# Attention phase: projection order, task placement table, prologue and epilogue interleave on all engines

A Trainium2 kernel in raw Bass, reviewed for correctness before it was run.

## The reference

~~~python
import numpy as np
import jax
import jax.numpy as jnp
def _softmax(x, axis=-1):
    return jax.nn.softmax(x, axis=axis)
def _gelu(x):
    return jax.nn.gelu(x, approximate=True)
def _silu(x):
    return jax.nn.silu(x)
def _sigmoid(x):
    return jax.nn.sigmoid(x)
def _layernorm(x, axis=-1, eps=1e-05):
    m = jnp.mean(x, axis=axis, keepdims=True)
    v = jnp.var(x, axis=axis, keepdims=True)
    return (x - m) / jnp.sqrt(v + eps)
def _scatter_add(tgt, idx, src, axis=0):
    return tgt.at[idx].add(src)
def _segment_sum(src, seg, n):
    return jax.ops.segment_sum(src, seg, n)
kernel_name = 'mk_seq_preln_d1_jaxref_r4_6d8ef3'
def setup_inputs(seed: int=0):
    np.random.seed(seed)
    _w = jnp.asarray
    def _L0_attn_setup():
        import jax, jax.numpy as jnp
        import numpy as np
        D_MODEL = 512
        N_QUERY = 4
        N_HEAD = 8
        D_HEAD = D_MODEL // (N_QUERY * N_HEAD)
        D_KV = D_HEAD * N_HEAD
        BATCH, SEQ = (2, 512)
        key = jax.random.key(seed)
        ks = jax.random.split(key, 5)
        w_scale = 1.0 / np.sqrt(D_MODEL).astype(np.float32)
        x = jax.random.normal(ks[0], (BATCH, SEQ, D_MODEL), jnp.float32)
        Wq = jax.random.normal(ks[1], (D_MODEL, D_MODEL), jnp.float32) * w_scale
        Wk = jax.random.normal(ks[2], (D_KV, D_MODEL), jnp.float32) * w_scale
        Wv = jax.random.normal(ks[3], (D_KV, D_MODEL), jnp.float32) * w_scale
        memory = jax.random.normal(ks[4], (D_KV, D_KV), jnp.float32) * 0.02
        memory_norm = jnp.ones((D_KV, 1), jnp.float32)
        memory_weight = jnp.ones((1,), jnp.float32)
        return dict(x=x, Wq=Wq, Wk=Wk, Wv=Wv, memory=memory, memory_norm=memory_norm, memory_weight=memory_weight)
    _L0_attn_in = _L0_attn_setup()
    def _L0_ffn_setup():
        import jax, jax.numpy as jnp
        import numpy as np
        TOP_K = 4
        ROUTED_SCALE = 1.0
        NORM_TOPK = True
        B, S, H = (1, 512, 512)
        E, I = (16, 192)
        IS = 192
        key = jax.random.key(seed)
        ks = jax.random.split(key, 8)
        s = 0.02
        return {'hidden_states': jax.random.normal(ks[0], (B, S, H), jnp.float32), 'router_w': jax.random.normal(ks[1], (E, H), jnp.float32) * s, 'e_bias': jax.random.normal(ks[2], (E,), jnp.float32) * s, 'gate_up_proj': jax.random.normal(ks[3], (E, 2 * I, H), jnp.float32) * s, 'down_proj': jax.random.normal(ks[4], (E, H, I), jnp.float32) * s, 'shared_gate_w': jax.random.normal(ks[5], (IS, H), jnp.float32) * s, 'shared_up_w': jax.random.normal(ks[6], (IS, H), jnp.float32) * s, 'shared_down_w': jax.random.normal(ks[7], (H, IS), jnp.float32) * s}
    _L0_ffn_in = _L0_ffn_setup()
    _d = {'L0_attn_x': _L0_attn_in['x'], 'L0_attn_Wq': _L0_attn_in['Wq'], 'L0_attn_Wk': _L0_attn_in['Wk'], 'L0_attn_Wv': _L0_attn_in['Wv'], 'L0_attn_memory': _L0_attn_in['memory'], 'L0_attn_memory_norm': _L0_attn_in['memory_norm'], 'L0_attn_memory_weight': _L0_attn_in['memory_weight'], 'L0_ffn_router_w': _L0_ffn_in['router_w'], 'L0_ffn_e_bias': _L0_ffn_in['e_bias'], 'L0_ffn_gate_up_proj': _L0_ffn_in['gate_up_proj'], 'L0_ffn_down_proj': _L0_ffn_in['down_proj'], 'L0_ffn_shared_gate_w': _L0_ffn_in['shared_gate_w'], 'L0_ffn_shared_up_w': _L0_ffn_in['shared_up_w'], 'L0_ffn_shared_down_w': _L0_ffn_in['shared_down_w']}
    _x0 = _d['L0_attn_x']
    _d['L0_attn_x'] = jax.random.normal(jax.random.fold_in(jax.random.key(seed), 1), (8, 512, 512), dtype=_x0.dtype)
    del _x0
    return _d
def reference(L0_attn_x, L0_attn_Wq, L0_attn_Wk, L0_attn_Wv, L0_attn_memory, L0_attn_memory_norm, L0_attn_memory_weight, L0_ffn_router_w, L0_ffn_e_bias, L0_ffn_gate_up_proj, L0_ffn_down_proj, L0_ffn_shared_gate_w, L0_ffn_shared_up_w, L0_ffn_shared_down_w):
    def _L0_attn_ref(x, Wq, Wk, Wv, memory, memory_norm, memory_weight):
        import jax, jax.numpy as jnp
        import numpy as np
        D_MODEL = 512
        N_QUERY = 4
        N_HEAD = 8
        D_HEAD = D_MODEL // (N_QUERY * N_HEAD)
        D_KV = D_HEAD * N_HEAD
        BATCH, SEQ = (2, 512)
        b, s, d = x.shape
        q = x @ Wq.T
        k = x @ Wk.T
        v = x @ Wv.T
        qh = q.reshape(b, s, N_QUERY, N_HEAD, D_HEAD)
        kh = k.reshape(b, s, N_HEAD, D_HEAD)
        vh = v.reshape(b, s, N_HEAD, D_HEAD)
        scale = np.float32(1.0 / np.sqrt(np.float32(D_HEAD)))
        scores = jnp.einsum('bsqhd,bthd->bqhst', qh, kh) * scale
        probs = jax.nn.softmax(scores, axis=-1)
        a_dot = jnp.einsum('bqhst,bthd->bsqhd', probs, vh)
        a_dot = a_dot.reshape(b, s, N_QUERY * N_HEAD, D_HEAD)
        sigma_q = jax.nn.elu(q.reshape(b, s, N_QUERY, D_KV))
        a_mem = sigma_q @ memory / (sigma_q @ memory_norm)
        a_mem = a_mem.reshape(b, s, N_QUERY * N_HEAD, D_HEAD)
        w = jax.nn.sigmoid(memory_weight)
        out = a_dot * (1.0 - w) + a_mem * w
        return out.reshape(b, s, D_MODEL)
    def _L0_ffn_ref(hidden_states, router_w, e_bias, gate_up_proj, down_proj, shared_gate_w, shared_up_w, shared_down_w):
        import jax, jax.numpy as jnp
        import numpy as np
        TOP_K = 4
        ROUTED_SCALE = 1.0
        NORM_TOPK = True
        B, S, H = (1, 512, 512)
        E, I = (16, 192)
        IS = 192
        orig_shape = hidden_states.shape
        x = hidden_states.reshape(-1, orig_shape[-1])
        T = x.shape[0]
        scores = jax.nn.sigmoid(x @ router_w.T)
        _, topk_idx = jax.lax.top_k(scores + e_bias[None, :], TOP_K)
        topk_w = jnp.take_along_axis(scores, topk_idx, axis=1)
        if NORM_TOPK:
            topk_w = topk_w / (topk_w.sum(axis=-1, keepdims=True) + 1e-20)
        topk_w = topk_w * ROUTED_SCALE
        combine = jnp.zeros((T, E), x.dtype).at[jnp.arange(T)[:, None], topk_idx].add(topk_w)
        def step(acc, xs):
            gu_w, d_w, c = xs
            gu = x @ gu_w.T
            g, u = jnp.split(gu, 2, axis=1)
            y = jax.nn.silu(g) * u @ d_w.T
            return (acc + c[:, None] * y, None)
        routed, _ = jax.lax.scan(step, jnp.zeros_like(x), (gate_up_proj, down_proj, combine.T))
        shared = jax.nn.silu(x @ shared_gate_w.T) * (x @ shared_up_w.T) @ shared_down_w.T
        return (routed + shared).reshape(orig_shape)
    x = L0_attn_x
    x = x + _L0_attn_ref(_layernorm(x, axis=-1), L0_attn_Wq, L0_attn_Wk, L0_attn_Wv, L0_attn_memory, L0_attn_memory_norm, L0_attn_memory_weight)
    x = x + _L0_ffn_ref(_layernorm(x, axis=-1), L0_ffn_router_w, L0_ffn_e_bias, L0_ffn_gate_up_proj, L0_ffn_down_proj, L0_ffn_shared_gate_w, L0_ffn_shared_up_w, L0_ffn_shared_down_w)
    return x
_drawn_inputs = setup_inputs
def setup_inputs(seed=0):
    import zlib
    import numpy as np
    out = dict(_drawn_inputs(seed))
    spreads = {'L0_attn_memory_norm': (1.0, 0.2)}
    factors = {'L0_ffn_router_w': 4.583,
     'L0_ffn_e_bias': 8.0,
     'L0_ffn_gate_up_proj': 3.954,
     'L0_ffn_down_proj': 3.957,
     'L0_ffn_shared_gate_w': 3.002,
     'L0_ffn_shared_up_w': 2.937,
     'L0_ffn_shared_down_w': 2.939}
    for name, (base, spread) in spreads.items():
        noise = np.random.default_rng([zlib.crc32(name.encode()), seed]).standard_normal(out[name].shape)
        drawn = base * np.exp(spread * noise) if base else spread * noise
        out[name] = jnp.asarray(drawn.astype(out[name].dtype))
    for name, factor in factors.items():
        out[name] = (out[name] * factor).astype(out[name].dtype)
    return out
~~~

## The kernel before

This version passed the check below.

Parts that the change does not touch are left out, as marked.

~~~python
from contextlib import ExitStack
import numpy as np
import concourse.bass as bass
from concourse import mybir
ALU = mybir.AluOpType
ACT = mybir.ActivationFunctionType
F32 = mybir.dt.float32
BF16 = mybir.dt.bfloat16
U32 = mybir.dt.uint32
I32 = mybir.dt.int32
AX_X = mybir.AxisListType.X
P = 128
D = 512
DC = D // P
SEQ = 512
NQ = 4
NH = 8
DH = 16
UT = 256
EPS = 1e-5
E = 16
K = 4
I = 192
IR = I - P
EARLY = 16
PARTS = 3
RW = 529
CW = D
TOK = D + E
ROWS = 6 * DH
MROWS = 2
MEM = 3
SCALE = 1.0 / float(np.sqrt(np.float32(DH)))
# ... lines 34 to 36 left out
def attention(nc, T, io, shared, keep, scratch):
    x, wq, wk, wv, memory, memory_norm, memory_weight, router_w, e_bias = io
    NU = T // UT
    ctx = ExitStack()
    def sb(name, shape, dt=F32):
        return ctx.enter_context(nc.sbuf_tensor(name, shape, dt))
    def sem(name):
        return ctx.enter_context(nc.semaphore(name))
# ... lines 45 to 96 left out
    ps_max = ctx.enter_context(nc.psum_tensor("ps_max", [P, 2, 2, SEQ], F32))
    ps_exp = ctx.enter_context(nc.psum_tensor("ps_exp", [P, 2, SEQ], F32))
    ps_pv = ctx.enter_context(nc.psum_tensor("ps_pv", [P, SEQ], F32))
    ps_misc = ctx.enter_context(nc.psum_tensor("ps_misc", [P, SEQ], F32))
# ... lines 101 to 174 left out
    QK_DMAS = NH * 16
    STAGED = 9 * 16
    ROUTER = 13
    SLOTS = 6
    NB = NU
    PHASES = [(0, None, None, 2), (2, 0, None, 1), (3, 1, None, 2), (5, 3, 0, 1), (6, 4, 1, NU - 7), (NU - 1, NB - 3, NU - 6, 1),
              (None, NB - 2, NU - 5, 1), (None, NB - 1, NU - 4, 1), (None, NB, NU - 3, 1), (None, None, NU - 2, 2)]
    def phases(eng, body, first, last):
        for a0, b0, c0, repeats in PHASES:
            if b0 is None:
                first() if c0 is None else last()
            elif repeats == 1:
                body(a0, b0, c0)
            else:
                with eng.Fori(0, repeats) as r:
                    body(*(None if i is None else r + i for i in (a0, b0, c0)))
    def heads_of(b):
        return [(k, 4 * b + k) for k in range(4)]
    PLACES = 32
    APART_A, APART_C = 26, 10
    MEM_ROUNDS = [[(0, 0), (0, 1), (0, 2)], [(0, 3), (1, 0), (1, 1)], [(1, 2), (1, 3)]]
    def schedule(of_a, of_next, of_c):
        def at(place):
            for table, p in ((of_a, place), (of_next, place - PLACES), (of_c, place)):
                for task in table.get(p, []):
                    task()
        return at
    def next_of(a):
        return None if a is None or (isinstance(a, int) and a == NU - 1) else a + 1
    def ends(tables, apart):
        for p in range(-PLACES, PLACES + apart * (len(tables) - 1)):
            for n, table in enumerate(tables):
                for task in table.get(p - apart * n, []):
                    task()
    def early(table):
        return {p: tasks for p, tasks in table.items() if p < 0}
    def prologue(of_a):
        ends([of_a(0), of_a(1), early(of_a(2))], APART_A)
    def epilogue(of_c):
        ends([of_c(NU - 2), of_c(NU - 1)], APART_C)
    def xn2_of(c):
        return keep["last_rows"] if isinstance(c, int) and c == NU - 1 else xn2
    def runs(g, lo, hi):
        return lo <= g < hi if isinstance(g, int) else True
    NG = 4 * NB
    block = ctx.enter_context(nc.Block())
    @block.sync
    def _(sp):
        def wait(s, n):
            sp.wait_ge(s, n)
            sp.sem_inc(s_spg, 1)
        def store_xm(a):
            wait(s_am, MEM * a + MEM)
            sp.dma_start(XM[bass.ds(a, 1)].rearrange("o t p d -> (o p) t d"), am[:]).then_inc(s_xmst, 16)
        def load_x(a):
            rows = x.rearrange("(u t p) d -> p u t d", p=P, t=2)
            sp.dma_start(x_sb[:, bass.ds(a % 2, 1)], rows[:, bass.ds(a, 1), :, :]).then_inc(s_x, 16)
        def stage_head(b, k, g):
# ... lines 233 to 241 left out
            for to, part in enumerate((0, 0, 0, 1, 1, 2)):
                sp.dma_start(ks[to * DH:(to + 1) * DH, k], kk[part * DH:(part + 1) * DH]).then_inc(s_stage[k], 16)
        def loads(a, b, c):
            if c is not None:
# ... lines 246 to 254 left out
        def next_x(a):
            if next_of(a) is not None:
                if not (isinstance(a, int) and a == 0):
                    wait(s_am, MEM * a)
                load_x(a + 1)
        def store_x2(c):
            wait(s_x2, 2 * c + 2)
            sp.dma_start(X2[bass.ds(c, 1)].rearrange("o t p d -> (o p) t d"), x2[:]).then_inc(s_x2st, 16)
        def store_xn2(c):
            wait(s_xn2, 2 * c + 2)
            sp.dma_start(XN2[bass.ds(c, 1)].rearrange("o t p d -> (o p) t d"), xn2_of(c)[:, :, 0:D]).then_inc(s_x2st, 16)
        def body(a, b, c):
            for k, g in heads_of(b):
                if runs(g, 0, NG):
                    stage_head(b, k, g)
                if k == 0:
                    loads(a, b, c)
                if k == 1:
                    next_x(a)
                if k == 2 and c is not None:
                    store_x2(c)
                    store_xn2(c)
        def first():
            next_x(0)
            next_x(1)
            store_xm(0)
        def last():
# ... lines 282 to 290 left out
        sp.dma_start(gate[:, 0:1], memory_weight.partition_broadcast(P)).then_inc(s_const, 16)
        sp.dma_start(w_sb[:, :, 0:D], wq).then_inc(s_w, 16)
        sp.dma_start(w_sb[:, :, D:D + P], wk).then_inc(s_w, 16)
        sp.dma_start(w_sb[:, :, D + P:], wv).then_inc(s_w, 16)
        sp.dma_start(mem_sb[:, 0:P], memory).then_inc(s_w, 16)
        sp.dma_start(mem_sb[:, P:P + 1], memory_norm).then_inc(s_w, 16)
        sp.dma_start(rw_sb[:], router_w).then_inc(s_eb, 16)
        sp.dma_start(eb_sb[:], e_bias.partition_broadcast(P)).then_inc(s_eb, 16)
# ... lines 299 to 302 left out
        sp.wait_ge(s_ws, 48)
        sp.wait_ge(s_x2st, 32 * NU)
    @block.gpsimd
    def _(pool):
# ... lines 307 to 317 left out
        def clear_sums():
            wait(s_zero, 1)
            wait(s_w, 16 * 5)
            late = SUM[1][EARLY * P:T].rearrange("(t p) d -> p t d", p=P)
            pool.dma_start(late, zero[:, 0:D].unsqueeze(1).to_broadcast([P, T // P - EARLY, D])).then_inc(s_clear, 16)
            for to in range(2):
                pool.dma_start(SUM[to][T:T + P], zero[:, 0:D]).then_inc(s_clear, 16)
        def rstd(u, mv_, rs_, ready, steps, done):
            wait(ready, 2 * u + 2)
            var = mv_[:, :, 1]
# ... lines 328 to 338 left out
        def split(a, chunk):
            wait(s_qf, 3 * a + 2 + chunk)
            if chunk == 0 and not (isinstance(a, int) and a == 0):
                wait(s_qk, QK_DMAS * a)
            of = slice(2, NQ + 1) if chunk == 0 else slice(0, 2)
            copy(parts[:, of, 0], qf[:, of]).then_inc(s_split, 1)
            wait(s_split, 6 * a + 3 * chunk + 1)
            pool.tensor_tensor(rest[:, of], qf[:, of], parts[:, of, 0], ALU.subtract).then_inc(s_split, 1)
            wait(s_split, 6 * a + 3 * chunk + 2)
            copy(parts[:, of, 1], rest[:, of]).then_inc(s_split, 1)
            wait(s_split, 6 * a + 3 * chunk + 3)
            pool.tensor_tensor(parts[:, of, 2], rest[:, of], parts[:, of, 1], ALU.subtract).then_inc(s_parts, 1)
        def store_split(a):
            wait(s_parts, 2 * a + 2)
            for h in range(NH):
                dst = QK[bass.ds(2 * (a // 2) + h // 4, 1), h % 4].rearrange("o q (s d) t -> (o d) (q s) t", d=DH)
                pool.dma_start(dst[:, :, bass.ds((a % 2) * UT, UT)],
                               parts[h * DH:(h + 1) * DH].rearrange("p q s t -> p (q s) t")).then_inc(s_qk, 16)
        def elu(a):
            wait(s_eq, a + 1)
            pool.tensor_scalar(sg[:], sg[:], 1.0, -1.0, ALU.min, ALU.add).then_inc(s_eq1, 1)
# ... lines 360 to 366 left out
        def scatter(c):
            wait(s_slot, c + 1)
            wait(s_xn2, 2 * c + 2)
            for t in range(2):
                for j in range(K):
                    at = slot_now[:, t, j:j + 1]
                    pool.indirect_dma_start(XS, bass.IndirectOffsetOnAxis(ap=at, axis=0), xn2_of(c)[:, t],
                                             None).then_inc(s_sct, 16)
        def of_a(a):
            if a is None:
                return {}
            return {-10: [lambda: rstd(a, mv, rs, s_mv, s_rst, s_rstd)],
                    10: [lambda: split(a, 0)], 16: [lambda: split(a, 1), lambda: elu(a), lambda: store_split(a)]}
        def of_c(c):
            if c is None:
                return {}
            of = {10: [lambda: rstd(c, mv2, rs2, s_mv2, s_rst2, s_rstd2)]}
            if not (isinstance(c, int) and c == NU - 1):
                of[31] = [lambda: scatter(c)]
            return of
        def body(a, b, c):
            at = schedule(of_a(a), of_a(next_of(a)), of_c(c))
            for k, g in heads_of(b):
                for p in range(8):
                    if p == 1 and runs(g, 0, NG):
                        stage_v(b, k, g)
                    at(8 * k + p)
        clear_sums()
        phases(pool, body, lambda: prologue(of_a), lambda: epilogue(of_c))
        pool.wait_ge(s_sct, (NU - 1) * 2 * K * 16)
        pool.wait_ge(s_clear, 16 * 3)
    @block.scalar
    def _(act):
        act.wait_ge(s_const, 16 * 5)
        act.activation(gate[:, 1:2], gate[:, 0:1], ACT.Exp, scale=-1.0).then_inc(s_gate, 1)
        def of_a(a):
            if a is None:
                return {}
            def xnT_out(t):
                act.wait_ge(s_xnTp, 2 * a + t + 1)
                act.activation(xnT[:, :, t * P:(t + 1) * P], ps_misc[:, :].rearrange("p (c t) -> p c t", c=DC),
                               ACT.Copy).then_inc(s_xnT, 1)
            def v_out():
                act.wait_ge(s_proj, 4 * a + 1)
                act.activation(v_all[:, bass.ds(2 * a, 2)], ps_misc[:, 0:UT].rearrange("p (t f) -> p t f", t=2),
                               ACT.Copy, scale=gate[:, 3:4]).then_inc(s_v, 1)
            def q_out(j):
                act.wait_ge(s_proj, 4 * a + (4, 2)[j])
                if j == 1 and not (isinstance(a, int) and a == 0):
                    act.wait_ge(s_parts, 2 * a)
                    act.wait_ge(s_sig, a)
                act.activation(qf[:, 2 * j:2 * j + 2], ps_misc[:, :].rearrange("p (q t) -> p q t", q=2),
                               ACT.Copy).then_inc(s_qf, 1)
            def k_out():
                act.wait_ge(s_proj, 4 * a + 3)
                act.activation(qf[:, NQ], ps_misc[:, 0:UT], ACT.Copy).then_inc(s_qf, 1)
            def exp_q():
                act.wait_ge(s_qf, 3 * a + 3)
                act.activation(sg[:], qf[:, 0:NQ], ACT.Exp).then_inc(s_eq, 1)
            return {-4: [lambda: xnT_out(0)], -2: [lambda: xnT_out(1)], 1: [v_out], 7: [lambda: q_out(1)], 9: [k_out],
                    15: [lambda: q_out(0)], 16: [exp_q]}
        def of_c(c):
            if c is None:
                return {}
            def xn2T_out(t):
                act.wait_ge(s_xn2Tp, 2 * c + t + 1)
                act.activation(xn2T[:, :, t * P:(t + 1) * P], ps_misc[:, :].rearrange("p (c t) -> p c t", c=DC),
                               ACT.Copy).then_inc(s_xn2T, 1)
            def exp_logits():
                act.wait_ge(s_lg, c + 1)
                act.activation(rt[:, 0], ps_misc[:, 0:2 * E].rearrange("p (t e) -> p t e", t=2), ACT.Exp,
                               scale=-1.0).then_inc(s_el, 1)
            return {16: [lambda: xn2T_out(0)], 20: [lambda: xn2T_out(1)], 25: [exp_logits]}
        def body(a, b, c):
            at = schedule(of_a(a), of_a(next_of(a)), of_c(c))
            def exps(g, s, qs_):
                for q in qs_:
                    n = 16 * g + 4 * s + q - 32
                    act.wait_ge(s_sc, n + 1)
                    if q == 0 and not (isinstance(g, int) and g < 3):
                        act.wait_ge(s_pv, 4 * g + s - 11)
                    act.activation(prob[:, s, q], ps_exp[:, q % 2], ACT.Exp, scale=SCALE).then_inc(s_exp, 1)
# ... lines 449 to 459 left out
            def max_rows(g, k):
                act.wait_ge(s_mT, g)
                for part in range(MROWS):
                    act.dma_start(qs[ROWS + part:ROWS + part + 1, (k + 3) % 4].rearrange("p q (s j) -> p (q s) j", j=P),
                                  mT[16 * part:16 * part + 16, (k + 1) % 2]).then_inc(s_mrow[(k + 3) % 4], 16)
            for k, g in heads_of(b):
                for s in range(4):
                    for half_ in range(2):
                        p = 2 * s + half_
                        if runs(g, 2, NG + 2):
                            exps(g, s, (2 * half_, 2 * half_ + 1))
                        if p == 0 and runs(g, 3, NG + 3):
                            oT_out(g)
                        if p == 4 and runs(g, 1, NG + 1):
                            max_rows(g, k)
                        at(8 * k + p)
                        if p == 3 and runs(g, 1, NG + 1):
                            mT_out(g, k)
        phases(act, body, lambda: prologue(of_a), lambda: epilogue(of_c))
    @block.vector
    def _(dve):
        dve.memset(ones[:], 1.0).then_inc(s_cst, 1)
        dve.memset(ks[ROWS:ROWS + 32, :, :], 1.0).then_inc(s_cst, 1)
        dve.memset(cnt[:], 0.0).then_inc(s_cst, 1)
        dve.wait_ge(s_gate, 1)
        dve.tensor_scalar(gate[:, 2:3], gate[:, 1:2], 1.0, None, ALU.add).then_inc(s_gate, 1)
# ... lines 486 to 499 left out
        dve.sem_inc(s_misc, 1)
        dve.wait_ge(s_w, 16 * 5)
        dve.tensor_scalar(mem_sb[:, 0:P], mem_sb[:, 0:P], gate[:, 1:2], None, ALU.mult).then_inc(s_memw, 1)
        def gated(s, n):
# ... lines 504 to 509 left out
        def of_a(a):
            if a is None:
                return {}
            def x_of(t):
                return x_sb[:, bass.ds(a % 2, 1), t].rearrange("p o d -> p (o d)")
            def a_stats(t):
                gated(s_x, 16 * a + 16)
                stats_of(a, t, x_of(t), stats, mv, s_bn, s_mv)
            def a_norm(t):
                dve.wait_ge(s_rstd, a + 1)
                if not (isinstance(a, int) and a == 0):
                    dve.wait_ge(s_xnTp, 2 * a)
                dve.tensor_scalar(xn[:, t], x_of(t), mv[:, t, 0:1], rs[:, 3, t:t + 1], ALU.subtract, ALU.mult).then_inc(s_xn, 1)
            def elu():
                dve.wait_ge(s_eq1, a + 1)
                if not (isinstance(a, int) and a == 0):
                    dve.wait_ge(s_amp, MEM * a)
                dve.tensor_tensor(sig[:], qf[:, 0:NQ], sg[:], ALU.max).then_inc(s_sig, 1)
            def mem_out(n):
                pieces = MEM_ROUNDS[n]
                dve.wait_ge(s_amp, MEM * a + n + 1)
                sums_ = ps_misc[:, 0:len(pieces) * (P + 1)].rearrange("p (i f) -> p i f", f=P + 1)
                dve.reciprocal(rn[:, n % 2, 0:len(pieces)].unsqueeze(2), sums_[:, :, P:P + 1]).then_inc(s_rn, 1)
                dve.wait_ge(s_rn, MEM * a + n + 1)
                if n == 0 and not (isinstance(a, int) and a == 0):
                    dve.wait_ge(s_xmst, 16 * a)
                for i, (t, q) in enumerate(pieces):
                    f = slice(q * P, (q + 1) * P)
                    last = dve.scalar_tensor_tensor(am[:, t, f], sums_[:, i, 0:P], rn[:, n % 2, i:i + 1], x_of(t)[:, f],
                                                    ALU.mult, ALU.add)
                last.then_inc(s_am, 1)
            return {-16: [lambda: a_stats(0)], -14: [lambda: a_stats(1)], -7: [lambda: a_norm(0)], -6: [lambda: a_norm(1)], 20: [elu], 21: [lambda: mem_out(0)], 23: [lambda: mem_out(1)],
                    31: [lambda: mem_out(2)]}
        def of_c(c):
            if c is None:
                return {}
            def c_residual(t):
                dve.wait_ge(s_xml, 16 * c + 16)
                dve.wait_ge(s_o, 8 * (c // 2) + 8)
                if not (isinstance(c, int) and c == 0):
                    dve.wait_ge(s_x2st, 32 * c)
                for hf in range(2):
# ... lines 552 to 556 left out
                last.then_inc(s_x2, 1)
            def c_stats(t):
                gated(s_x2, 2 * c + t + 1)
                stats_of(c, t, x2[:, t], stats2, mv2, s_bn2, s_mv2)
            def c_norm(t):
                if not (isinstance(c, int) and c in (0, NU - 1)):
                    dve.wait_ge(s_sct, 2 * K * 16 * c)
                    dve.wait_ge(s_xn2Tp, 2 * c)
                dve.wait_ge(s_rstd2, c + 1)
                dve.tensor_scalar(xn2_of(c)[:, t, 0:D], x2[:, t], mv2[:, t, 0:1], rs2[:, 3, t:t + 1], ALU.subtract,
                                  ALU.mult).then_inc(s_xn2, 1)
            def link(ins, n):
                ins.then_inc(s_rt, 1)
                gated(s_rt, ROUTER * c + n)
            def router():
                if isinstance(c, int) and c == 0:
                    dve.wait_ge(s_eb, 48)
# ... lines 574 to 576 left out
                link(dve.tensor_tensor(rt[:, 2], rt[:, 1], eb_sb[:, :].unsqueeze(1).to_broadcast([P, 2, E]), ALU.add), 3)
            def best():
                for t in range(2):
                    link(dve.max(top8[:, t], rt[:, 2, t]), 4 + t)
                for t in range(2):
                    link(dve.max_index(idx8[:, t], top8[:, t], rt[:, 2, t]), 6 + t)
            def chosen():
                link(dve.tensor_copy(idxf[:], idx8[:, :, 0:K]), 8)
                link(dve.tensor_tensor(mk[:], iota16[:, 0:E].unsqueeze(1).unsqueeze(1).to_broadcast([P, 2, K, E]),
                                       idxf[:, :, :].unsqueeze(3).to_broadcast([P, 2, K, E]), ALU.is_equal), 9)
                dve.tensor_reduce(mkb[:], mk[:, :, :, :].rearrange("p t k e -> p t e k"), AX_X, ALU.max).then_inc(s_mkb, 1)
            def weights():
                link(dve.tensor_tensor(rt[:, 2], mkb[:], rt[:, 1], ALU.mult), 10)
                link(dve.tensor_reduce(wk4[:, 0, :, 0:1], rt[:, 2], AX_X, ALU.add), 11)
# ... lines 591 to 593 left out
            def link2(ins, n):
                ins.then_inc(s_rt2, 1)
                dve.wait_ge(s_rt2, SLOTS * c + n)
            def ranks_of():
                dve.wait_ge(s_rkp, c + 1)
                ranks = ps_misc[:, 0:3 * E].rearrange("p (t e) -> p t e", e=E)
                link2(dve.tensor_tensor(rk[:, 0], ranks[:, 0:2], cnt[:, 0].unsqueeze(1).to_broadcast([P, 2, E]), ALU.add), 1)
                dve.tensor_tensor(cnt[:, 0], ranks[:, 2], cnt[:, 0], ALU.add).then_inc(s_misc, 1)
            def slots():
                link2(dve.reciprocal(wk4[:, 2, :, 0:1], wk4[:, 1, :, 0:1]), 2)
                link2(dve.tensor_tensor(xn2_of(c)[:, :, CW:CW + E], rt[:, 2], wk4[:, 2, :, 0:1].to_broadcast([P, 2, E]),
                                        ALU.mult), 3)
                link2(dve.tensor_tensor(rk[:, 1], rk[:, 0], ebase[:, :].unsqueeze(1).to_broadcast([P, 2, E]), ALU.add), 4)
                link2(dve.tensor_tensor(mw[:], mk[:], rk[:, 1].unsqueeze(2).to_broadcast([P, 2, K, E]), ALU.mult), 5)
                link2(dve.tensor_reduce(slotf[:], mw[:], AX_X, ALU.add), 6)
                last = isinstance(c, int) and c == NU - 1
                if not (last or isinstance(c, int) and c == 0):
                    dve.wait_ge(s_sct, 2 * K * 16 * c)
                dve.tensor_scalar(xn2_of(c)[:, :, TOK:TOK + 1].bitcast(U32), tokf[:, :].unsqueeze(2), -float(UT), None, ALU.add)
                dve.tensor_copy((keep["last_slots"] if last else slot_now)[:], slotf[:]).then_inc(s_slot, 1)
            return {6: [lambda: c_residual(0)], 7: [lambda: c_residual(1)], 8: [lambda: c_stats(0)], 9: [lambda: c_stats(1)],
                    13: [lambda: c_norm(0)], 14: [lambda: c_norm(1)], 26: [router], 27: [best], 28: [chosen],
                    29: [ranks_of], 30: [weights], 31: [slots]}
        def body(a, b, c):
            at = schedule(of_a(a), of_a(next_of(a)), of_c(c))
            def split_max(g, k):
                dve.wait_ge(s_maxd, 8 * g)
                j = (k + 1) % 2
                if not (isinstance(g, int) and g < 3):
                    dve.wait_ge(s_mTp, g - 2)
                dve.tensor_scalar(mb[:, j, 0], mx[:, j], -1.0, None, ALU.mult).then_inc(s_mh, 1)
                dve.wait_ge(s_mh, g)
# ... lines 626 to 638 left out
                                  rec[:, :].unsqueeze(2).to_broadcast([P, 16, DH]), ALU.mult).then_inc(s_o, 1)
            for k, g in heads_of(b):
                for s in range(4):
                    for half_ in range(2):
                        p = 2 * s + half_
                        if p == 0 and runs(g, 1, NG + 1):
                            split_max(g, k)
                        if runs(g, 0, NG):
                            maxima(g, k, s, half_)
                        if p == 2 and runs(g, 3, NG + 3):
                            o_out(g, k)
                        at(8 * k + p)
        phases(dve, body, lambda: prologue(of_a), lambda: epilogue(of_c))
    @block.tensor
    def _(pe):
        pe.wait_ge(s_const, 16 * 5)
        pe.wait_ge(s_cst, 5)
        last_use = []
        def free_misc():
            for s, n in last_use:
                pe.wait_ge(s, n)
        def set_free(s, n):
            last_use[:] = [(s, n)]
        def transposes(src, t, ready, n, done):
            pe.wait_ge(ready, n)
            for i in range(DC):
                mm = pe.transpose(ps_misc[:, i * P:(i + 1) * P], src[:, t, i * P:(i + 1) * P], identf[:])
            mm.then_inc(done, 1)
        def of_a(a):
            if a is None:
                return {}
            def a_T(t):
                free_misc()
                transposes(xn, t, s_xn, 2 * a + t + 1, s_xnTp)
                set_free(s_xnT, 2 * a + t + 1)
            def a_v():
                free_misc()
                if isinstance(a, int) and a == 0:
                    pe.wait_ge(s_w, 16 * 5)
                pe.wait_ge(s_xnT, 2 * a + 2)
                for t in range(2):
                    for i in range(DC):
                        mm = pe.matmul(ps_misc[:, t * P:(t + 1) * P], xnT[:, i, t * P:(t + 1) * P],
                                       w_sb[:, i, D + P:D + 2 * P], start=(i == 0), stop=(i == DC - 1))
                mm.then_inc(s_proj, 1)
                set_free(s_v, a + 1)
            def a_q(j, part):
                steps = [(q, i) for q in range(2) for i in range(DC)]
                if part == 0:
                    free_misc()
                for q, i in steps[(0, 3, 6)[part]:(3, 6, 8)[part]]:
                    o = (2 * j + q) * P
                    mm = pe.matmul(ps_misc[:, q * UT:(q + 1) * UT], w_sb[:, i, o:o + P], xnT[:, i], start=(i == 0),
                                   stop=(i == DC - 1))
                if part == 2:
                    mm.then_inc(s_proj, 1)
                    set_free(s_qf, 3 * a + (3, 1)[j])
            def a_k():
                free_misc()
                for i in range(DC):
                    mm = pe.matmul(ps_misc[:, 0:UT], w_sb[:, i, D:D + P], xnT[:, i], start=(i == 0), stop=(i == DC - 1))
                mm.then_inc(s_proj, 1)
                set_free(s_qf, 3 * a + 2)
            def a_mem(n):
                free_misc()
                if isinstance(a, int) and a == 0 and n == 0:
                    pe.wait_ge(s_memw, 1)
                pe.wait_ge(s_sig, a + 1)
                for i, (t, q) in enumerate(MEM_ROUNDS[n]):
                    mm = pe.matmul(ps_misc[:, i * (P + 1):(i + 1) * (P + 1)], sig[:, q, t * P:(t + 1) * P], mem_sb[:],
                                   start=True, stop=True)
                mm.then_inc(s_amp, 1)
                set_free(s_am, MEM * a + n + 1)
            return {-4: [lambda: a_T(0)], -2: [lambda: a_T(1)], 1: [a_v], 5: [lambda: a_q(1, 0)], 6: [lambda: a_q(1, 1)],
                    7: [lambda: a_q(1, 2)], 9: [a_k], 13: [lambda: a_q(0, 0)], 14: [lambda: a_q(0, 1)], 15: [lambda: a_q(0, 2)],
                    21: [lambda: a_mem(0)], 23: [lambda: a_mem(1)], 31: [lambda: a_mem(2)]}
        def of_c(c):
            if c is None:
                return {}
            def c_T(t):
                free_misc()
                transposes(xn2_of(c), t, s_xn2, 2 * c + t + 1, s_xn2Tp)
                set_free(s_xn2T, 2 * c + t + 1)
            def c_logits():
                if isinstance(c, int) and c == 0:
                    pe.wait_ge(s_eb, 48)
                free_misc()
                pe.wait_ge(s_xn2T, 2 * c + 2)
                for t in range(2):
                    for i in range(DC):
                        mm = pe.matmul(ps_misc[:, t * E:(t + 1) * E], xn2T[:, i, t * P:(t + 1) * P], rw_sb[:, i],
                                       start=(i == 0), stop=(i == DC - 1))
                mm.then_inc(s_lg, 1)
                set_free(s_el, c + 1)
            def c_rank():
                free_misc()
                pe.wait_ge(s_mkb, c + 1)
                for to, terms in enumerate((((before, 0),), ((before, 1), (ones, 0)), ((ones, 0), (ones, 1)))):
                    for n, (m, t) in enumerate(terms):
                        mm = pe.matmul(ps_misc[:, to * E:(to + 1) * E], m[:], mkb[:, t], start=(n == 0),
                                       stop=(n == len(terms) - 1))
                mm.then_inc(s_rkp, 1)
                set_free(s_misc, c + 2)
            return {16: [lambda: c_T(0)], 20: [lambda: c_T(1)], 25: [c_logits], 29: [c_rank]}
        def body(a, b, c):
            last_use[:] = ([(s_xnT, 2 * a + 2)] if a is not None else [(s_am, MEM * NU)]) + (
                [(s_am, MEM * a)] if a is not None else []) + ([(s_misc, c + 1)] if c is not None else [])
            at = schedule(of_a(a), of_a(next_of(a)), of_c(c))
            def scores_for_max(g, k, s, p):
                if not (isinstance(g, int) and 8 * g + 2 * s + p < 2):
                    pe.wait_ge(s_maxd, 8 * g + 2 * s + p - 1)
                if s == 0 and p == 0:
                    pe.wait_ge(s_stage[k], STAGED * (b + 1))
                for i in range(2):
                    st = 2 * p + i
                    mm = pe.matmul(ps_max[:, p, i], qs[0:ROWS, k, s, st * P:(st + 1) * P], ks[0:ROWS, k], start=True,
                                   stop=True)
                mm.then_inc(s_maxp, 1)
            def scores(g, k, s, qs_):
                kk = (k + 2) % 4
# ... lines 759 to 767 left out
            def pv(g, kk, t, n):
# ... lines 769 to 773 left out
                for q in range(NQ):
                    mm = pe.matmul(ps_pv[32 * q:32 * q + 32, :], vs[:, kk, t], prob[:, t, q], start=(t == 0), stop=(t == 3))
                mm.then_inc(s_pv, 1)
            def max_T(g, k):
                free_misc()
                pe.wait_ge(s_mb, g)
                pe.transpose(misc_b[0:32, 0:P], mb[:, (k + 1) % 2].rearrange("p a n -> p (a n)"), identb[:]).then_inc(s_mTp, 1)
                set_free(s_mT, g)
            def o_T(g):
                free_misc()
                pe.wait_ge(s_oT, g - 2)
                for i in range(4):
                    mm = pe.transpose(ps_misc[:, i * P:(i + 1) * P], oT[:, i * P:(i + 1) * P], identf[:])
                mm.then_inc(s_otp, 1)
                set_free(s_o, g - 2)
            for k, g in heads_of(b):
                for s in range(4):
                    for half_ in range(2):
# ... lines 792 to 796 left out
                        if runs(g, 2, NG + 2):
                            scores(g, k, s, (2 * half_ + 1,))
                        if p == 0 and runs(g, 3, NG + 3):
                            for t in (2, 3):
                                pv(g - 1, (k + 1) % 4, t, 4 * g - 12 + t)
                        if p == 4 and runs(g, 2, NG + 2):
                            for t in (0, 1):
                                pv(g, (k + 2) % 4, t, 4 * g - 8 + t)
                        at(8 * k + p)
                        if p == 2 and runs(g, 3, NG + 3):
                            o_T(g)
                        if p == 3 and runs(g, 1, NG + 1):
                            max_T(g, k)
        def last():
            last_use[:] = [(s_misc, NU - 1)]
            epilogue(of_c)
        phases(pe, body, lambda: prologue(of_a), last)
    ctx.close()
def feed_forward(nc, T, io, keep, scratch, out):
    wts_w, dnr_w = io
    NT = T // P
    NR = NT * K + E
    LATE = NT - EARLY
# ... lines 820 to 822 left out
    W = DC * 2 * I + D
    POOL_PADS = 10
    PIECES = [[(0, slice(0, I))], [(2 * P, slice(0, P)), (I, slice(P, I))]]
    ORDER = [t0 + 2 * n for n in range(LATE // 2) for t0 in (EARLY, 0)]
    ZERO_ROW = sizes(T)[1]
    ctx = ExitStack()
    def sb(name, shape, dt=F32):
        return ctx.enter_context(nc.sbuf_tensor(name, shape, dt))
    def sem(name):
        return ctx.enter_context(nc.semaphore(name))
# ... lines 833 to 859 left out
    ps_x = ctx.enter_context(nc.psum_tensor("ps_x", [P, 2, DC, P], F32))
    ps_gu = ctx.enter_context(nc.psum_tensor("ps_gu", [P, 2, D], F32))
    ps_h = ctx.enter_context(nc.psum_tensor("ps_h", [P, DC, P], F32))
    ps_y = ctx.enter_context(nc.psum_tensor("ps_y", [P, 2, D], F32))
# ... lines 864 to 895 left out
    SHARED, ROUTED = 0, 1
# ... lines 897 to 1086 left out
    def _(dve):
# ... lines 1088 to 1112 left out
        def onehots():
            step(dve.tensor_tensor(onehot[:], jt[:, 1].unsqueeze(2).to_broadcast(bc), iota16[:, :].unsqueeze(1).to_broadcast(bc),
                                   ALU.is_equal))
            step(dve.tensor_tensor(big, onehot[:], small[:, 6].unsqueeze(1).to_broadcast(bc), ALU.mult))
        def tables():
            step(dve.tensor_reduce(jt[:, 3], big, AX_X, ALU.add))
            step(dve.tensor_tensor(jt[:, 3], jt[:, 3], jrow[:, 1], ALU.add))
# ... lines 1120 to 1124 left out
        def hT_out(pair):
            dve.wait_ge(s_hp, pair.h + 1)
            after(dve.wait_ge, s_yp, pair.h)
            dve.tensor_copy(hT[:], ps_h[:, 0:3]).then_inc(s_hT, 1)
        def weights(pair):
            for i in range(2):
                dve.wait_ge(s_x[pair.slot(i)], 16 * pair.q + 16)
# ... lines 1132 to 1190 left out
    def _(pe):
        def transpose_x(pair):
            for i in range(2):
# ... lines 1194 to 1196 left out
                for d in range(DC):
                    mm = pe.transpose(ps_x[:, i, d], xt[:, slot, d * P:(d + 1) * P], identf[:])
                mm.then_inc(s_xp, 1)
        def experts(pair):
            if not pair.exists or pair.kind == SHARED:
                return [None, None]
            return [pe.value_load(tab[0:1, 1, bass.ds(j, 1)], min_val=0, max_val=E - 1) for j in pair.j]
        def of_expert(e, part):
            return wts_sb[:, bass.ds(e, 1), part].rearrange("p o n -> p (o n)")
        def gate_up(pair, i, e):
# ... lines 1207 to 1210 left out
            for d in range(DC):
                w = sgu_sb[:, d] if pair.kind == SHARED else of_expert(e, slice(2 * I * d, 2 * I * (d + 1)))
                mm = pe.matmul(ps_gu[:, i, 0:2 * I], xT[:, i, d], w, start=(d == 0), stop=(d == DC - 1))
            mm.then_inc(s_gu, 1)
        def transpose_h(pair):
            pe.wait_ge(s_h, 2 * pair.h + 2)
# ... lines 1217 to 1220 left out
        def down(pair, es):
# ... lines 1222 to 1228 left out
            for i in range(2):
                half = slice(i * IR, (i + 1) * IR)
                w = sdnr_sb[half] if pair.kind == SHARED else dnr_sb[half, pair.par]
                mm = pe.matmul(ps_y[:, i], hT[half, 2], w, start=False, stop=True)
            mm.then_inc(s_yp, 1)
        def body(before, pair, following, later):
            if is_at(pair, H0):
# ... lines 1236 to 1251 left out
INPUTS = ["wq", "wk", "wv", "memory", "memory_norm", "memory_weight", "router_w", "e_bias"]
def build(nc, T, a, out):
    zero_row = sizes(T)[1]
    NU = T // UT
    def dram(name, shape, dt=F32):
        return nc.dram_tensor(name, shape, dt).ap()
# ... lines 1258 to 1271 left out
def constants(T):
# ... lines 1273 to 1277 left out
    return {
        "c_identf": np.eye(P, dtype=np.float32),
        "c_before": (i[:, None] < i[None, :]).astype(np.float32),
        "c_iota16": np.tile(np.arange(E, dtype=np.float32), (P, 1)),
        "c_iotap": i[:, None].astype(np.float32),
        "c_ebase": np.tile(np.arange(E, dtype=np.float32) * stride, (P, 1)),
        "c_jrow": np.tile(jrow.astype(np.float32), (P, 1, 1)),
    }
def kept(nc, ctx, T):
    def sb(name, shape, dt=F32):
        return ctx.enter_context(nc.sbuf_tensor(name, shape, dt))
# ... lines 1289 to 1292 left out
def kernel(L0_attn_x, L0_attn_Wq, L0_attn_Wk, L0_attn_Wv, L0_attn_memory, L0_attn_memory_norm, L0_attn_memory_weight,
# ... lines 1294 to 1301 left out
    B, S, _ = x.shape
    T = B * S
# ... lines 1304 to 1325 left out
    a = {k: nc.dram_tensor(f"in_{k}", v.shape, mybir.dt.from_np(v.dtype), kind="ExternalInput").ap() for k, v in arrays.items()}
    out = nc.dram_tensor("out", [B, S, D], F32, kind="ExternalOutput").ap()
# ... lines 1328 to 1331 left out
~~~

## The change

The change retimes the software pipeline of the attention phase so that engines wait less on the single shared PSUM bank `ps_misc`. K is projected first and split over two places across the body boundary, V moves behind the second half of Q, and the max transpose swaps places with the output transpose. The norm, router and slot tasks of unit c start earlier and are spread out. The first two units are overlapped piecewise in the prologue, the last two are set 13 places apart, and the next x tile is loaded one head earlier.

~~~diff
--- before.py
+++ after.py
@@ -190,9 +190,9 @@
                     body(*(None if i is None else r + i for i in (a0, b0, c0)))
     def heads_of(b):
         return [(k, 4 * b + k) for k in range(4)]
     PLACES = 32
-    APART_A, APART_C = 26, 10
+    APART_C = 13
     MEM_ROUNDS = [[(0, 0), (0, 1), (0, 2)], [(0, 3), (1, 0), (1, 1)], [(1, 2), (1, 3)]]
     def schedule(of_a, of_next, of_c):
         def at(place):
             for table, p in ((of_a, place), (of_next, place - PLACES), (of_c, place)):
@@ -200,19 +200,20 @@
                     task()
         return at
     def next_of(a):
         return None if a is None or (isinstance(a, int) and a == NU - 1) else a + 1
-    def ends(tables, apart):
-        for p in range(-PLACES, PLACES + apart * (len(tables) - 1)):
-            for n, table in enumerate(tables):
-                for task in table.get(p - apart * n, []):
+    def ends(tables):
+        for p in range(-PLACES, 3 * PLACES):
+            for table, by in tables:
+                for task in table.get(p - by, []):
                     task()
-    def early(table):
-        return {p: tasks for p, tasks in table.items() if p < 0}
+    def part(table, lo, hi):
+        return {p: tasks for p, tasks in table.items() if lo <= p < hi}
     def prologue(of_a):
-        ends([of_a(0), of_a(1), early(of_a(2))], APART_A)
+        ends([(part(of_a(0), -PLACES, 21), 0), (part(of_a(1), -PLACES, 20), 22), (part(of_a(0), 21, PLACES), 17),
+              (part(of_a(1), 20, PLACES), 30), (part(of_a(2), -PLACES, 0), 70)])
     def epilogue(of_c):
-        ends([of_c(NU - 2), of_c(NU - 1)], APART_C)
+        ends([(of_c(NU - 2), 0), (of_c(NU - 1), APART_C)])
     def xn2_of(c):
         return keep["last_rows"] if isinstance(c, int) and c == NU - 1 else xn2
     def runs(g, lo, hi):
         return lo <= g < hi if isinstance(g, int) else True
@@ -268,9 +269,8 @@
                 if runs(g, 0, NG):
                     stage_head(b, k, g)
                 if k == 0:
                     loads(a, b, c)
-                if k == 1:
                     next_x(a)
                 if k == 2 and c is not None:
                     store_x2(c)
                     store_xn2(c)
@@ -379,9 +379,9 @@
                     10: [lambda: split(a, 0)], 16: [lambda: split(a, 1), lambda: elu(a), lambda: store_split(a)]}
         def of_c(c):
             if c is None:
                 return {}
-            of = {10: [lambda: rstd(c, mv2, rs2, s_mv2, s_rst2, s_rstd2)]}
+            of = {8: [lambda: rstd(c, mv2, rs2, s_mv2, s_rst2, s_rstd2)]}
             if not (isinstance(c, int) and c == NU - 1):
                 of[31] = [lambda: scatter(c)]
             return of
         def body(a, b, c):
@@ -406,26 +406,27 @@
                 act.wait_ge(s_xnTp, 2 * a + t + 1)
                 act.activation(xnT[:, :, t * P:(t + 1) * P], ps_misc[:, :].rearrange("p (c t) -> p c t", c=DC),
                                ACT.Copy).then_inc(s_xnT, 1)
             def v_out():
-                act.wait_ge(s_proj, 4 * a + 1)
+                act.wait_ge(s_proj, 4 * a + 3)
                 act.activation(v_all[:, bass.ds(2 * a, 2)], ps_misc[:, 0:UT].rearrange("p (t f) -> p t f", t=2),
                                ACT.Copy, scale=gate[:, 3:4]).then_inc(s_v, 1)
             def q_out(j):
                 act.wait_ge(s_proj, 4 * a + (4, 2)[j])
                 if j == 1 and not (isinstance(a, int) and a == 0):
-                    act.wait_ge(s_parts, 2 * a)
                     act.wait_ge(s_sig, a)
                 act.activation(qf[:, 2 * j:2 * j + 2], ps_misc[:, :].rearrange("p (q t) -> p q t", q=2),
                                ACT.Copy).then_inc(s_qf, 1)
             def k_out():
-                act.wait_ge(s_proj, 4 * a + 3)
+                act.wait_ge(s_proj, 4 * a + 1)
+                if not (isinstance(a, int) and a == 0):
+                    act.wait_ge(s_parts, 2 * a)
                 act.activation(qf[:, NQ], ps_misc[:, 0:UT], ACT.Copy).then_inc(s_qf, 1)
             def exp_q():
                 act.wait_ge(s_qf, 3 * a + 3)
                 act.activation(sg[:], qf[:, 0:NQ], ACT.Exp).then_inc(s_eq, 1)
-            return {-4: [lambda: xnT_out(0)], -2: [lambda: xnT_out(1)], 1: [v_out], 7: [lambda: q_out(1)], 9: [k_out],
-                    15: [lambda: q_out(0)], 16: [exp_q]}
+            return {-4: [lambda: xnT_out(0)], -2: [lambda: xnT_out(1)], 1: [k_out], 7: [lambda: q_out(1)], 9: [v_out],
+                    15: [lambda: q_out(0)], 17: [exp_q]}
         def of_c(c):
             if c is None:
                 return {}
             def xn2T_out(t):
@@ -435,9 +436,9 @@
             def exp_logits():
                 act.wait_ge(s_lg, c + 1)
                 act.activation(rt[:, 0], ps_misc[:, 0:2 * E].rearrange("p (t e) -> p t e", t=2), ACT.Exp,
                                scale=-1.0).then_inc(s_el, 1)
-            return {16: [lambda: xn2T_out(0)], 20: [lambda: xn2T_out(1)], 25: [exp_logits]}
+            return {12: [lambda: xn2T_out(0)], 16: [lambda: xn2T_out(1)], 17: [exp_logits]}
         def body(a, b, c):
             at = schedule(of_a(a), of_a(next_of(a)), of_c(c))
             def exps(g, s, qs_):
                 for q in qs_:
@@ -469,12 +470,12 @@
                         if runs(g, 2, NG + 2):
                             exps(g, s, (2 * half_, 2 * half_ + 1))
                         if p == 0 and runs(g, 3, NG + 3):
                             oT_out(g)
-                        if p == 4 and runs(g, 1, NG + 1):
+                        if p == 3 and runs(g, 1, NG + 1):
                             max_rows(g, k)
                         at(8 * k + p)
-                        if p == 3 and runs(g, 1, NG + 1):
+                        if p == 2 and runs(g, 1, NG + 1):
                             mT_out(g, k)
         phases(act, body, lambda: prologue(of_a), lambda: epilogue(of_c))
     @block.vector
     def _(dve):
@@ -537,10 +538,10 @@
                     f = slice(q * P, (q + 1) * P)
                     last = dve.scalar_tensor_tensor(am[:, t, f], sums_[:, i, 0:P], rn[:, n % 2, i:i + 1], x_of(t)[:, f],
                                                     ALU.mult, ALU.add)
                 last.then_inc(s_am, 1)
-            return {-16: [lambda: a_stats(0)], -14: [lambda: a_stats(1)], -7: [lambda: a_norm(0)], -6: [lambda: a_norm(1)], 20: [elu], 21: [lambda: mem_out(0)], 23: [lambda: mem_out(1)],
-                    31: [lambda: mem_out(2)]}
+            return {-19: [lambda: a_stats(0)], -18: [lambda: a_stats(1)], -7: [lambda: a_norm(0)], -6: [lambda: a_norm(1)],
+                    20: [elu], 21: [lambda: mem_out(0)], 23: [lambda: mem_out(1)], 29: [lambda: mem_out(2)]}
         def of_c(c):
             if c is None:
                 return {}
             def c_residual(t):
@@ -610,11 +611,11 @@
                 if not (last or isinstance(c, int) and c == 0):
                     dve.wait_ge(s_sct, 2 * K * 16 * c)
                 dve.tensor_scalar(xn2_of(c)[:, :, TOK:TOK + 1].bitcast(U32), tokf[:, :].unsqueeze(2), -float(UT), None, ALU.add)
                 dve.tensor_copy((keep["last_slots"] if last else slot_now)[:], slotf[:]).then_inc(s_slot, 1)
-            return {6: [lambda: c_residual(0)], 7: [lambda: c_residual(1)], 8: [lambda: c_stats(0)], 9: [lambda: c_stats(1)],
-                    13: [lambda: c_norm(0)], 14: [lambda: c_norm(1)], 26: [router], 27: [best], 28: [chosen],
-                    29: [ranks_of], 30: [weights], 31: [slots]}
+            return {4: [lambda: c_residual(0)], 5: [lambda: c_residual(1)], 6: [lambda: c_stats(0)], 7: [lambda: c_stats(1)],
+                    10: [lambda: c_norm(0)], 11: [lambda: c_norm(1)], 18: [router], 19: [best], 22: [chosen],
+                    25: [ranks_of], 28: [weights], 30: [slots]}
         def body(a, b, c):
             at = schedule(of_a(a), of_a(next_of(a)), of_c(c))
             def split_max(g, k):
                 dve.wait_ge(s_maxd, 8 * g)
@@ -644,9 +645,9 @@
                         if p == 0 and runs(g, 1, NG + 1):
                             split_max(g, k)
                         if runs(g, 0, NG):
                             maxima(g, k, s, half_)
-                        if p == 2 and runs(g, 3, NG + 3):
+                        if p == 3 and runs(g, 3, NG + 3):
                             o_out(g, k)
                         at(8 * k + p)
         phases(dve, body, lambda: prologue(of_a), lambda: epilogue(of_c))
     @block.tensor
@@ -672,11 +673,8 @@
                 transposes(xn, t, s_xn, 2 * a + t + 1, s_xnTp)
                 set_free(s_xnT, 2 * a + t + 1)
             def a_v():
                 free_misc()
-                if isinstance(a, int) and a == 0:
-                    pe.wait_ge(s_w, 16 * 5)
-                pe.wait_ge(s_xnT, 2 * a + 2)
                 for t in range(2):
                     for i in range(DC):
                         mm = pe.matmul(ps_misc[:, t * P:(t + 1) * P], xnT[:, i, t * P:(t + 1) * P],
                                        w_sb[:, i, D + P:D + 2 * P], start=(i == 0), stop=(i == DC - 1))
@@ -691,15 +689,20 @@
                     mm = pe.matmul(ps_misc[:, q * UT:(q + 1) * UT], w_sb[:, i, o:o + P], xnT[:, i], start=(i == 0),
                                    stop=(i == DC - 1))
                 if part == 2:
                     mm.then_inc(s_proj, 1)
-                    set_free(s_qf, 3 * a + (3, 1)[j])
-            def a_k():
-                free_misc()
-                for i in range(DC):
+                    set_free(s_qf, 3 * a + (3, 2)[j])
+            def a_k(part):
+                if part == 0:
+                    free_misc()
+                    if isinstance(a, int) and a == 0:
+                        pe.wait_ge(s_w, 16 * 5)
+                    pe.wait_ge(s_xnT, 2 * a + 2)
+                for i in (0, 1) if part == 0 else (2, 3):
                     mm = pe.matmul(ps_misc[:, 0:UT], w_sb[:, i, D:D + P], xnT[:, i], start=(i == 0), stop=(i == DC - 1))
-                mm.then_inc(s_proj, 1)
-                set_free(s_qf, 3 * a + 2)
+                if part == 1:
+                    mm.then_inc(s_proj, 1)
+                    set_free(s_qf, 3 * a + 1)
             def a_mem(n):
                 free_misc()
                 if isinstance(a, int) and a == 0 and n == 0:
                     pe.wait_ge(s_memw, 1)
@@ -708,11 +711,12 @@
                     mm = pe.matmul(ps_misc[:, i * (P + 1):(i + 1) * (P + 1)], sig[:, q, t * P:(t + 1) * P], mem_sb[:],
                                    start=True, stop=True)
                 mm.then_inc(s_amp, 1)
                 set_free(s_am, MEM * a + n + 1)
-            return {-4: [lambda: a_T(0)], -2: [lambda: a_T(1)], 1: [a_v], 5: [lambda: a_q(1, 0)], 6: [lambda: a_q(1, 1)],
-                    7: [lambda: a_q(1, 2)], 9: [a_k], 13: [lambda: a_q(0, 0)], 14: [lambda: a_q(0, 1)], 15: [lambda: a_q(0, 2)],
-                    21: [lambda: a_mem(0)], 23: [lambda: a_mem(1)], 31: [lambda: a_mem(2)]}
+            return {-4: [lambda: a_T(0)], -2: [lambda: a_T(1)], -1: [lambda: a_k(0)], 1: [lambda: a_k(1)],
+                    5: [lambda: a_q(1, 0)], 6: [lambda: a_q(1, 1)], 7: [lambda: a_q(1, 2)], 9: [a_v],
+                    13: [lambda: a_q(0, 0)], 14: [lambda: a_q(0, 1)], 15: [lambda: a_q(0, 2)],
+                    21: [lambda: a_mem(0)], 23: [lambda: a_mem(1)], 29: [lambda: a_mem(2)]}
         def of_c(c):
             if c is None:
                 return {}
             def c_T(t):
@@ -738,12 +742,12 @@
                         mm = pe.matmul(ps_misc[:, to * E:(to + 1) * E], m[:], mkb[:, t], start=(n == 0),
                                        stop=(n == len(terms) - 1))
                 mm.then_inc(s_rkp, 1)
                 set_free(s_misc, c + 2)
-            return {16: [lambda: c_T(0)], 20: [lambda: c_T(1)], 25: [c_logits], 29: [c_rank]}
+            return {12: [lambda: c_T(0)], 16: [lambda: c_T(1)], 17: [c_logits], 25: [c_rank]}
         def body(a, b, c):
-            last_use[:] = ([(s_xnT, 2 * a + 2)] if a is not None else [(s_am, MEM * NU)]) + (
-                [(s_am, MEM * a)] if a is not None else []) + ([(s_misc, c + 1)] if c is not None else [])
+            last_use[:] = ([(s_xnT, 2 * a + 2)] if a is not None else []) + [(s_am, MEM * (NU if a is None else a))] + (
+                [(s_misc, c + 1)] if c is not None else [])
             at = schedule(of_a(a), of_a(next_of(a)), of_c(c))
             def scores_for_max(g, k, s, p):
                 if not (isinstance(g, int) and 8 * g + 2 * s + p < 2):
                     pe.wait_ge(s_maxd, 8 * g + 2 * s + p - 1)
@@ -802,12 +806,12 @@
                         if p == 4 and runs(g, 2, NG + 2):
                             for t in (0, 1):
                                 pv(g, (k + 2) % 4, t, 4 * g - 8 + t)
                         at(8 * k + p)
-                        if p == 2 and runs(g, 3, NG + 3):
+                        if p == 2 and runs(g, 1, NG + 1):
+                            max_T(g, k)
+                        if p == 3 and runs(g, 3, NG + 3):
                             o_T(g)
-                        if p == 3 and runs(g, 1, NG + 1):
-                            max_T(g, k)
         def last():
             last_use[:] = [(s_misc, NU - 1)]
             epilogue(of_c)
         phases(pe, body, lambda: prologue(of_a), last)
~~~

## The check

The check is the build for the chip, then a run in the instruction-level simulator with its race detector on. The run must end, and the outputs must be finite and agree with the reference within bounds. The ways it can end:

A. it passes
B. a data race: two accesses to the same memory (SBUF, PSUM or DRAM) that nothing orders, a PSUM bank conflict among them
C. a semaphore race: a wait that different increments can meet, or an increment or clear that is not ordered with a wait and can change what the wait sees
D. deadlock or hang: instructions wait on each other for ever, whether the build finds the cycle, the simulator stops, or the run times out
E. NaN or inf turns up in an output or on the way
F. wrong values: finite, but they differ from the reference by more than the check allows
G. a read of memory that was never written or still holds another tile's data, or an access out of bounds
H. the build refuses the kernel: no space, an operand or instruction that the hardware rules do not allow, or a check of the builder such as low-precision accumulation
I. the chip stops the program with an error

## The review, before the run

Sizes: T = 4096, NU = 16, b = a-2, c = a-5, 32 places per body.

**`ps_misc` on PE, steady body.** The order is now:
- 1 `a_k(1)`, 2 `max_T`, 3 `o_T`, 5-7 `a_q(1)`, 9 `a_v`, 10 `max_T`, 11 `o_T`
- 12 `c_T(0)`, 13-15 `a_q(0)`, 16 `c_T(1)`, 17 logits, 18 `max_T`, 19 `o_T`
- 21 and 23 `a_mem`, 25 rank, 26 `max_T`, 27 `o_T`
- 28 `a_T(0)`, 29 `a_mem(2)`, 30 `a_T(1)`, 31 `a_k(0)`

No user falls inside a split accumulation group (31 to 1, 5-7, 13-15). `a_k(1)` skips `free_misc`, but nothing touches the bank after `a_k(0)`. Its `set_free(s_qf, 3 * a + 1)` then replaces the list reset at the body start. Every other user frees on the reader of its predecessor.

**Least trusted place: bodies with a = None.** They end on `o_T` at place 27, yet the next body resets `last_use` to `s_am` and `s_misc`, without `s_o`. The first user there is `max_T(g)` for g = 60 or 64. It waits `s_mb` ≥ g, which `split_max(g)` raises on DVE after `o_out(g-1)` in program order, so the read of the bank is over. For g = 56 the last user was `a_mem(2)` of unit 15, covered by `s_am` ≥ 48. For the epilogue it is rank(13), covered by `s_misc` ≥ 15.

**Counts after the reorder.**
- `s_proj`: K 4a+1, Q1 4a+2, V 4a+3, Q0 4a+4. These match `k_out`, `q_out` and `v_out`.
- `s_qf`: K +1, Q1 +2, Q0 +3. `split` chunk 0 reads qf[2:5] at 3a+2, after both K and Q1; chunk 1 reads at 3a+3.

**`qf`, `sg`, `sig`.** `k_out` is now the first writer of `qf` and carries `act.wait_ge(s_parts, 2 * a)`. `q_out(1)` keeps `s_sig`, and ACT order covers `q_out(0)` and `exp_q`.

**`oT`.** Swapping the transposes removes the old implication that `mT_out` follows `o_T`. `oT_out(g)` reads PV results issued at p = 0 of g, after `o_T(g-1)` on PE, so waiting for them orders the overwrite. PV at p = 4 still follows `o_T`.

**`x_sb` and `s_x`.** `next_x(a)` waits `s_am` ≥ 3a, so unit a-1 no longer needs the slot. From `next_x(1)` on, DVE saw the previous load in `a_stats` before those increments, so these loads do not mix with the one before on the semaphore. In the prologue, unit 1 stats run at 3 and 4, before unit 0 `mem_out(2)` at 46.

**Prologue.**
- PE runs unit 0 projections, unit 1 projections (18-37), unit 0 memory (38, 40, 46), unit 1 memory (51, 53, 59), then unit 2 at 66-69.
- DVE runs unit 0 elu at 20, memory 38-46, unit 1 elu at 50 (`s_amp` ≥ 3), memory 51-59, unit 2 norm at 63 and 64.
- `sig` is not overwritten early. `s_xmst` ≥ 16 needs only `store_xm(0)`, which waits `s_am` ≥ 3. No cycle found.

**Epilogue, 13 apart.**
- DVE finishes slots(14) at 30 before router(15) at 31, so `s_rt`, `rt`, `mk` and `wk4` do not mix.
- PE runs rank(14), then T0(15), both at 25 with table 14 first.
- `exp_logits(15)` follows N1(15) and rank(14), hence router(14).
- R0(15) needs the stores of unit 14, and N1(14) at 11 precedes it.

**Other orders.** `c_residual` at 4 needs `s_o` ≥ 4b-4, and 4b-3 was already reached in the previous body. `c_norm` at 10 waits `s_sct` from the scatter at place 31. DVE `o_out` at p = 3 waits PE `o_T` at p = 3; PE has no scheduled task at 3, 11, 19 or 27 that needs later DVE work.

**Numerics and build.** The arithmetic and shapes are unchanged. No visible assignment shadows the new `part` helper.

The rest of the risk sits in lines not shown: `loads`, SP `last`, and the waits of `oT_out`, `mT_out` and `o_out`.

Chances: A 88, B 4, C 1.5, D 4, E 0.3, F 1, G 0.5, H 0.5, I 0.2.

Forecast: A

## The result

The version passed the check.

## An earlier try

An earlier version of this change gave wrong values:

~~~text
output 0 (8, 512, 512): relative error 8.570e-02 (under 2e-2 is asked for); farthest at (7, 231, 413): -3.2916595935821533 for 0.9503494501113892
~~~

From that version to this one:

~~~diff
--- before.py
+++ after.py
@@ -185,19 +185,19 @@
                 first() if c0 is None else last()
             elif repeats == 1:
                 body(a0, b0, c0)
             else:
                 with eng.Fori(0, repeats) as r:
                     body(*(None if i is None else r + i for i in (a0, b0, c0)))
     def heads_of(b):
         return [(k, 4 * b + k) for k in range(4)]
     PLACES = 32
-    APART_C = 10
+    APART_C = 13
     MEM_ROUNDS = [[(0, 0), (0, 1), (0, 2)], [(0, 3), (1, 0), (1, 1)], [(1, 2), (1, 3)]]
     def schedule(of_a, of_next, of_c):
         def at(place):
             for table, p in ((of_a, place), (of_next, place - PLACES), (of_c, place)):
                 for task in table.get(p, []):
                     task()
         return at
     def next_of(a):
         return None if a is None or (isinstance(a, int) and a == NU - 1) else a + 1
~~~

## Which parts matter

Each of these was run through the same check:

- the change without its part at lines 383 to 416 (from `of = {10: [lambda: rstd(c, mv2, rs2, s_mv2, s_rst2, s_rstd2)]}`) of the kernel before: failed with a data race ("PsumBankConflict: PSUM bank conflict (core 0): PE WRITE(ps_misc) and the earlier Activation READ(ps_misc) both use PSUM bank 7, partitions 0-31, and nothing orders them: the earlier instruction is Activation instruction #6 and engine PE is only synchronized with Activation instructions through #5. Two engines may not access one 2048-byte PSUM bank within the same 32-partition quadrant at the same time, reads included and whether or not their bytes overlap (here partitions 0-127 on Activation and 0-127 on PE): the bank is one single-ported RAM per partiti")
- the change without its part at lines 421 to 439 (from `act.wait_ge(s_proj, 4 * a + 3)`) of the kernel before: deadlocked ("DeadlockException: Deadlock detected! / simulate(): machine quiescent with 48 timeline(s) still parked — deadlock: /   core 0 I-2023: parked on SemWait { wait: SyncWait { sync_type: semaphore, id: 115, ant_name: Some("s_proj_in_psum"), wait_mode: sem_ge_imm, wait_value: Some(3), wait_reg: None }, receive_overhead_ns: 8 }")

## Why

The changed orders hold on two counts. Each reader of `ps_misc` waits for its own writer, and the last two units stay far enough apart for their shared router tiles. One earlier try and two runs with a part left out test these directly.

**Distance in the epilogue (decided by the earlier try).** Units 14 and 15 share `rt`.
- `weights` writes `rt[:, 2]` at place 28 and `slots` reads it at 30, in `link2(dve.tensor_tensor(xn2_of(c)[:, :, CW:CW + E], rt[:, 2], ...`.
- `router` writes it at 18, in `link(dve.tensor_tensor(rt[:, 2], rt[:, 1], eb_sb[:, :]...`.
- With `APART_C = 10`, `router` of unit 15 lands at 28. `ends` walks the tables in list order, so DVE ran weights(14), router(15), best(15), slots(14). Unit 14's combine weights were then formed from unit 15's biased scores.
- The farthest error fits. (7, 231) is token 7·512 + 231 = 3815, inside unit 14 (3584 to 3839).
- Both accesses are on DVE, and the waits in `link` on `s_rt` order them, so the fault showed up as wrong values rather than as a race.
- With 13, `router` of unit 15 lands at 31, after slots(14).

The kernel before had router at 26 and slots at 31, so 10 was enough. The change widened that span from 5 places to 12 by moving router to 18 and slots to 30. A distance of 12 would put slots(14) and router(15) at one place with unit 14 listed first, which the code suggests is still in order (not run).

At distance 10 the other shared router tiles were already in order: `mk` is rewritten by chosen(15) at 32, and `wk4` by weights(15) at 38.

**V after K (decided by a run).** PE now raises `s_proj` for K, Q1, V, Q0 as 4a+1 to 4a+4. `v_out` must therefore wait `act.wait_ge(s_proj, 4 * a + 3)`. The run that restored 4a+1 there let `v_out` pass on K's increment and read bank 7 with nothing tying it to `a_v`. `a_v` waits only for `q_out(1)`, through `s_qf` at 3a+2. The message names an Activation read #6 with PE synchronized through #5. That fits if activations are counted from one, starting with the gate's Exp: two `xnT_out`, `k_out`, `q_out(1)`, then `v_out` as sixth. The run also put `rstd` of c back at place 10 and the `s_parts` wait back into `q_out(1)`; the message concerns neither.

**ACT order must follow PE order (decided by a run).** The second run restored `k_out`'s old wait and the old ACT tables, with `v_out` at 1, `q_out(1)` at 7 and `k_out` at 9.
- On ACT, `v_out` stands before `k_out` and waits `s_proj` ≥ 3 for unit 0, the parked wait in the message.
- On PE, `a_k` is done, and `a_q(1, 0)`, which stands before `a_v`, waits in `free_misc` for `s_qf` ≥ 1.
- Only `q_out` and `k_out` raise `s_qf`, and on ACT all of them are behind `v_out`. Only `a_v` brings `s_proj` to 3, and it is behind `a_q(1)`. Neither engine can move.

The same part carried the `s_parts` wait in `k_out` and the router tasks' ACT places, so this run does not test those alone.

**Held by code, not isolated by a run.** `k_out`, now the first writer of `qf`, waits `act.wait_ge(s_parts, 2 * a)` before overwriting what Pool split. `a_k` is cut over the body boundary, and no other user of `ps_misc` falls between places 31 and 1. The prologue offsets and the bodies with a = None passed as part of the whole; no run removes their guards.

## On a chip

No chip run is shown. The page "PSUM — Partial Sum Buffer" says the hardware does not arbitrate two engines on one bank and quadrant but raises an error and can return wrong data, so the chip too depends entirely on the semaphore order around `ps_misc`. Whether the new placement saves time is shown by nothing here.

## The review in hindsight

The forecast was right. The deciding step was "DVE finishes slots(14) at 30 before router(15) at 31", which is exactly the condition the earlier try with distance 10 broke. The `s_proj` recount also covered the threshold that the first run with a part left out broke; the place of `v_out` in the ACT order, which the second run broke, was not spelled out.

Three points were loose. The epilogue line rightly listed `s_rt`, `mk` and `wk4` beside `rt`, but did not say that these need less distance. Counting the places shows that only the `rt[:, 2]` read in `slots` would have been hit at 10. The review did not give the smallest distance that keeps slots(14) before router(15), which by the code is 12 and would have shown how thin the margin is: one place.

"No visible assignment shadows the new `part` helper" is not literally true. `max_rows` and `stage_head` loop over a local `part`, and `a_q` and `a_k` take a parameter of that name. It is harmless, because none of these functions calls the helper.

The least trust went to the bodies with a = None, while the runs put the sharp edges at the epilogue distance and the K/V exchange.

## What to carry to other kernels

When tasks of a software pipeline are moved, recompute for every shared scratch tile the span from its first write to its last read, and compare it with the distance between overlapping units. A stale distance on one in-order engine can give wrong values with no race reported, as it did here. When producers that share one counting semaphore are reordered, change each consumer's threshold and the consumers' own order together: here the old threshold gave a PSUM bank conflict and the old order gave a deadlock.
